# A change to a kernel

A Trainium2 kernel in raw Bass. Each change is traced through the code before it is run; then its result is given, and at the end why.

## The inputs

From the reference program:

~~~python
kernel_name = 'mk_flamingo_gated_d1_seqx_r8_0f966a'
~~~

The reference program's inputs, by name, type and shape:

~~~text
x: float32 [8, 256, 128]
ctx_1024: float32 [8, 64, 128]
g_xattn: float32 [1]
g_ffn: float32 [1]
L0_xattn_Wq: float32 [128, 128]
L0_xattn_Wkv: float32 [128, 256]
L0_xattn_Wout: float32 [128, 128]
L0_xattn_bout: float32 [128]
L0_ffn_Wg: float32 [128, 8]
L0_ffn_bg: float32 [8]
L0_ffn_W1: float32 [8, 128, 512]
L0_ffn_W2: float32 [8, 128, 512]
L0_ffn_W3: float32 [8, 512, 128]
~~~

## The kernel

This version passes the check below. Parts that the changes do not touch are left out, as marked.

~~~python
import concourse.bass as bass
from concourse import mybir
from contextlib import ExitStack
def flamingo_gated_block(nc, x, ctx, g_xattn, g_ffn, wq, wk, wv, wout, bout, wg, bg, w1, w2, w3,
                         slots_dram, answers_dram, out):
    fp32, bf16 = mybir.dt.float32, mybir.dt.bfloat16
    i32, u32 = mybir.dt.int32, mybir.dt.uint32
    ALU = mybir.AluOpType
    ACT = mybir.ActivationFunctionType
    AX = mybir.AxisListType
    B, N, D = x.shape
    M = ctx.shape[1]
# ... lines 13 to 15 left out
    UNITS = 2 * B
    KEYS = M + N
    T = B * N
    TILES = T // 128
    GROUPS = ((0, 1), (1, 1), (2, 2), (4, 2), (6, 2))
    GROUP_OF = [g for g, (_, n) in enumerate(GROUPS) for _ in range(n)]
    STORES = B // 2
    E, _, H = w1.shape
    HC = H // 128
    TOPK = 2
# ... lines 26 to 37 left out
    ROW = D + 2
# ... lines 39 to 43 left out
    with es:
        def sb(name, shape, dt=fp32):
            return es.enter_context(nc.sbuf_tensor(name, shape, dt))
        def sem(name):
            return es.enter_context(nc.semaphore(name))
        PS = es.enter_context(nc.psum_tensor("PS", [128, 8, 512], fp32))
        xs = sb("xs", [128, TILES, D])
# ... lines 51 to 56 left out
        wqs = sb("wqs", [128, D])
        wks = sb("wks", [128, D])
        wvs = sb("wvs", [128, D])
        wos = sb("wos", [128, D])
        bb = sb("bb", [128, D])
        minus = sb("minus", [1, KEYS], bf16)
        wgs = sb("wgs", [128, E])
        bg2 = sb("bg2", [128, 2, E])
# ... lines 65 to 68 left out
        ident = sb("ident", [128, 128])
# ... lines 70 to 76 left out
        iotak = sb("iotak", [128, 4, E], u32)
# ... lines 78 to 83 left out
        mv2 = sb("mv2", [128, 2, 2, 2])
        veps2 = sb("veps2", [128, 2, 2])
        rstd2 = sb("rstd2", [128, 2, 2])
# ... lines 87 to 91 left out
        rows = sb("rows", [128, B, TOPK, 2, ROW])
        lg = sb("lg", [128, 2, E])
        top = sb("top", [128, 2, 8])
        topi = sb("topi", [128, 2, 8], u32)
        oh = sb("oh", [128, 4, E], bf16)
        base = sb("base", [128, 2, E])
        e01 = sb("e01", [128, 2])
        s01 = sb("s01", [128, 2])
        invert2 = sb("invert2", [128, 2])
# ... lines 101 to 106 stand in the diff
        xn = [ptf[:, o + 2 * D * i:o + 2 * D * i + 2 * D].rearrange("p (t d) -> p t d", d=D) for i in range(2)]
        o += 4 * D
        ctxs = ptf[:, o:o + 4 * D].rearrange("p (t d) -> p t d", d=D)
        rowsf = rows[:, :, :, :, :].rearrange("p b k t c -> p (b k t c)")
        rest = [work[:, 0:N + KEYS]] + [rowsf[:, (N + KEYS) * i:(N + KEYS) * (i + 1)] for i in range(B - 1)]
        rq = [v[:, 0:N] for v in rest]
        rk = [v[:, N:N + KEYS] for v in rest]
        att = work[:, 0:4 * D].rearrange("p (a m v c) -> p a m v c", a=2, v=2, m=2 * UP)
        ots = work[:, 2 * N:4 * N].rearrange("p (a n) -> p a n", a=2)
        attT = work[:, 4 * N:5 * N]
        h2t = work[:, 5 * N:6 * N]
        def keys_of(r, g):
            b0, n = GROUPS[g]
            return kst[r, b0 * PAIRS * KEYS:(b0 + n) * PAIRS * KEYS].rearrange("p (g b k) -> p g b k", g=PAIRS, b=n)
        def queries_of(r, g):
            b0, n = GROUPS[g]
# ... lines 123 to 129 left out
        ex = room(E * ST_TILES * ROW).rearrange("p (e s c) -> p e s c", e=E, s=ST_TILES)
# ... lines 131 to 133 left out
        yr = room(2 * ST_TILES * D).rearrange("p (a s d) -> p a s d", a=2, s=ST_TILES)
# ... lines 135 to 142 left out
        def vplaces(p0, p1, b, chunk, n):
            v = vp[p0:p1, (b * 3 + chunk) * 2 * PAIRS * VB:(b * 3 + chunk + n) * 2 * PAIRS * VB]
            return bass.AP(tensor=v.tensor, offset=v.offset,
                           ap=[v.ap[0], [2 * VB, n * PAIRS], [VB + HD + 1, 2], [1, HD]])
        def vones(p0, p1, b, chunk, par, n):
            v = vp[p0:p1, (b * 3 + chunk) * 2 * PAIRS * VB + par * VB + 9 * par + HD:
                   (b * 3 + chunk) * 2 * PAIRS * VB + par * VB + 9 * par + HD + 1]
            return bass.AP(tensor=v.tensor, offset=v.offset,
                           ap=[v.ap[0], [3 * 2 * PAIRS * VB, B - b], [2 * VB, n * PAIRS]])
        w_in = sem("w_in")
        x_in = [sem(f"x_in{g}") for g in range(len(GROUPS))]
# ... lines 154 to 158 left out
        fixed_in = [sem(f"fixed_in{g}") for g in range(len(GROUPS))]
        consts = sem("consts")
# ... lines 161 to 164 left out
        stat = sem("stat")
        eps_added = sem("eps_added")
        rstd_ready = sem("rstd_ready")
# ... lines 168 to 184 left out
        stack_in = [sem(f"stack_in{g}") for g in range(len(GROUPS))]
# ... lines 186 to 198 left out
        att_done = sem("att_done")
# ... lines 200 to 202 left out
        x1_done = sem("x1_done")
        tanh_done = sem("tanh_done")
        h2_ready = sem("h2_ready")
        h2T_ready = sem("h2T_ready")
        h2T_done = sem("h2T_done")
        lg_ready = sem("lg_ready")
        route = sem("route")
        top_ready = sem("top_ready")
        oh_ready = sem("oh_ready")
        e01_done = sem("e01_done")
        pos_ready = sem("pos_ready")
        wts_done = sem("wts_done")
        picked = sem("picked")
# ... lines 216 to 221 stand in the diff
        ex_in = [sem(f"ex_in{e}") for e in range(E)]
        xT_ready = sem("xT_ready")
        xT_done = sem("xT_done")
        h_ready = sem("h_ready")
        gate_done = sem("gate_done")
# ... lines 227 to 229 left out
        yo_ready = sem("yo_ready")
        last_ready = sem("last_ready")
        yr_done = sem("yr_done")
        added = sem("added")
        stored = sem("stored")
# ... lines 235 to 241 stand in the diff
        AT_S1 = -2 * SL
        AT_MAX = -2 * SL + 2
        AT_MT = -SL + 4
        AT_MROW = -SL + 5
        AT_S2 = 0
        AT_EXP = 1
        AT_SEL = (9, 17)
        AT_PV = tuple(SL + 5 + 2 * i for i in range(5))
        AT_OTS = SL + 15
        AT_OT = 2 * SL + 4
        AT_INV = 2 * SL + 5
        AT_NORM = 2 * SL + 6
        AT_ATTT = 2 * SL + 8
        AT_ATTC = 2 * SL + 10
        AT_PROJ = 2 * SL + 12
        AT_X1 = 2 * SL + 14
        AT_STAT = (2 * SL + 15, 3 * SL + 1)
        AT_RSTD = 3 * SL + 1
        AT_TOK = 3 * SL + 6
        AT_H2T = 3 * SL + 8
        AT_H2C = 3 * SL + 10
        AT_LG = 3 * SL + 12
        AT_TOP = (3 * SL + 14, 3 * SL + 15, 4 * SL + 1, 4 * SL + 3)
        AT_E01 = 4 * SL + 2
        AT_WTS = 4 * SL + 6
# ... lines 267 to 289 stand in the diff
        MISC = PS[:, 7, N:2 * N]
# ... lines 291 to 297 stand in the diff
            b = U // 2
            return GROUP_OF[b], b - GROUPS[GROUP_OF[b]][0], UP * (U % 2)
        places = nc.dram_tensor("places", (SLOTS, ROW), fp32, kind="Internal").ap()
        block = es.enter_context(nc.Block())
        def load_q(eng, g, par, r, landed):
            row = 64 * par + HD * r
            b0, n = GROUPS[g]
# ... lines 305 to 308 left out
        def load_k(eng, g, par, r, landed):
            row = 64 * par + HD * r
            b0, n = GROUPS[g]
# ... lines 312 to 336 left out
        def _(sp):
            def load_tokens(g):
                b0, n = GROUPS[g]
                sp.dma_start(xs[:, 2 * b0:2 * (b0 + n), :], x_tiles(x)[:, 2 * b0:2 * (b0 + n), :]).then_inc(x_in[g], 16)
# ... lines 341 to 346 left out
            for s, w in ((gx, g_xattn.partition_broadcast(128)), (gf, g_ffn.partition_broadcast(128)), (wgs, wg),
                         (bg2[:, 0, :], bg.partition_broadcast(128)), (bg2[:, 1, :], bg.partition_broadcast(128)),
# ... lines 349 to 353 left out
            def load_minus(g):
                b0, n = GROUPS[g]
                for par in range(2):
                    mn = minus[:, :]
                    sp.dma_start(kst[64 * par + QROW:64 * par + KROWS, b0 * PAIRS * KEYS:(b0 + n) * PAIRS * KEYS]
                                 .rearrange("p (a k) -> p a k", k=KEYS),
                                 bass.AP(tensor=mn.tensor, offset=mn.offset,
                                         ap=[mn.ap[0], [0, n * PAIRS], [1, KEYS]])).then_inc(fixed_in[g], 16)
            sp.wait_ge(consts, 4)
# ... lines 363 to 382 left out
            def store_tokens(g):
                sp.wait_ge(x1_done, 2 * g + 2)
                sp.dma_start(x_tiles(out)[:, 4 * g:4 * g + 4, :], xs[:, 4 * g:4 * g + 4, :]).then_inc(stored, 16)
# ... lines 386 to 407 left out
            sp.wait_ge(st_ready, 2 * UP * UNITS)
# ... lines 409 to 418 left out
            sp.wait_ge(added, 16 * ST_TILES * E)
        @block.gpsimd
        def _(pool):
            nc.gpsimd.memset(ident[:, :], 0.0).then_inc(consts, 1)
            pool.wait_ge(consts, 1)
            nc.gpsimd.affine_select(out=ident[:, :], in_=ident[:, :], compare_op=ALU.not_equal, fill=1.0, base=0,
                                    pattern=[[-1, 128]], channel_multiplier=1).then_inc(consts, 1)
            nc.gpsimd.memset(half[:, :], -0.5).then_inc(consts, 1)
            nc.gpsimd.memset(minus[:, :], -1.0).then_inc(consts, 1)
            def rstd_of(g):
                b0, n = GROUPS[g]
                t0, t1 = 2 * b0, 2 * (b0 + n)
                pool.wait_ge(stat, 2 * t1)
                nc.gpsimd.tensor_scalar(veps[:, t0:t1], mv[:, t0:t1, 1], 1.0, EPS, ALU.mult, ALU.add
                                        ).then_inc(eps_added, 1)
                pool.wait_ge(eps_added, g + 1)
                nc.gpsimd.tensor_tensor(rstd[:, t0:t1], veps[:, t0:t1], half[:, 0:t1 - t0], ALU.pow
                                        ).then_inc(rstd_ready, 1)
            def third_parts(b):
                pool.wait_ge(q2_done, b + 1)
                nc.gpsimd.tensor_tensor(qp[:, 2, b, :], rq[b], qp[:, 1, b, :], ALU.subtract).then_inc(q3_done, 1)
                pool.wait_ge(k2_done, b + 1)
                nc.gpsimd.tensor_tensor(kp[:, 2, b, :], rk[b], kp[:, 1, b, :], ALU.subtract).then_inc(k3_done, 1)
            rstd_of(0)
            nc.gpsimd.memset(qmask[:, :], 0.0).then_inc(consts, 1)
            nc.gpsimd.memset(ones[:, :], 1.0).then_inc(consts, 1)
            nc.gpsimd.memset(kmask[:, :], BEYOND).then_inc(consts, 1)
            nc.gpsimd.memset(blank[:, :, :], 0.0).then_inc(consts, 1)
            rstd_of(1)
            pool.wait_ge(consts, 8)
            def masks(p0, step):
                qv, kv = qmask[p0:p0 + 64, :], kmask[p0:p0 + 64, :]
                nc.gpsimd.affine_select(out=qv, in_=qv, compare_op=ALU.not_equal, fill=(EVEN, ODD)[step], base=step,
                                        pattern=[[-1, 128]], channel_multiplier=2).then_inc(consts, 1)
                nc.gpsimd.affine_select(out=kv, in_=kv, compare_op=ALU.is_ge, fill=(NEXT, 0.0)[step], base=step - 2,
                                        pattern=[[1, 128]], channel_multiplier=-2).then_inc(consts, 1)
# ... lines 455 to 463 left out
            pool.wait_ge(consts, 10)
            masks(0, 1)
            pool.wait_ge(consts, 12)
            masks(64, 0)
            pool.wait_ge(consts, 14)
            masks(64, 1)
            pool.wait_ge(consts, 16)
# ... lines 471 to 476 left out
            nc.gpsimd.affine_select(out=tri[:, :], in_=ones[:, :], compare_op=ALU.is_ge, fill=0.0, base=0,
                                    pattern=[[1, 128]], channel_multiplier=-1).then_inc(consts, 1)
            nc.gpsimd.iota(iotak[:, :, :].bitcast(i32), pattern=[[0, 4], [1, E]], base=0, channel_multiplier=0
                           ).then_inc(consts, 1)
            nc.gpsimd.memset(invert2[:, :], -1.0).then_inc(consts, 1)
            nc.gpsimd.iota(base[:, 0, :], pattern=[[T, E]], base=-1, channel_multiplier=0,
                           allow_small_or_imprecise_dtypes=True).then_inc(consts, 1)
            nc.gpsimd.memset(lastrow[:, :], 0.0).then_inc(consts, 1)
# ... lines 485 to 490 stand in the diff
            pool.wait_ge(k2_done, B)
            for b in range(2, B):
                third_parts(b)
            pool.wait_ge(q3_done, B)
            pool.wait_ge(k3_done, B)
            nc.gpsimd.iota(rows[:, :, :, :, D:D + 1].rearrange("p b k t c -> p (b k t) c").bitcast(i32),
                           pattern=[[2 * 128, B], [0, TOPK], [128, 2], [0, 1]], base=0,
                           channel_multiplier=1).then_inc(consts, 1)
            pool.wait_ge(small_in, 16 * 10)
            pool.wait_ge(tanh_done, 1)
            nc.gpsimd.tensor_scalar(bb[:, :], bb[:, :], tgx[:, 0:1], None, ALU.mult).then_inc(bias_scaled, 1)
            def add_bias(b):
# ... lines 503 to 506 left out
                xv = xs[:, 2 * b:2 * b + 2, :]
                nc.gpsimd.tensor_tensor(xv, xv, bass.AP(tensor=bv.tensor, offset=bv.offset,
                                                        ap=[bv.ap[0], [0, 2], [1, D]]), ALU.add
                                        ).then_inc(bias_added, 1)
            def clear_slots(e):
                if e == 0:
                    pool.wait_ge(consts, N_CONSTS)
# ... lines 514 to 522 left out
                nc.gpsimd.affine_select(out=mid, in_=mid, compare_op=ALU.is_ge, fill=0.0, base=0,
                                        pattern=[[0, UP], [1, 128]], channel_multiplier=-1).then_inc(sel_done, 1)
            def norm_batch(b):
                pool.wait_ge(stat, S_STAT + 4 * (b + 1))
                nc.gpsimd.tensor_scalar(veps2[:, b % 2, :], mv2[:, b % 2, :, 1], 1.0, EPS, ALU.mult, ALU.add
                                        ).then_inc(eps_added, 1)
# ... lines 529 to 534 stand in the diff
                                                rstd2[:, b % 2, t:t + 1], -1.0, ALU.mult, ALU.mult)
                c.then_inc(rstd_ready, 1)
            def weights(b):
                pool.wait_ge(e01_done, b + 1)
                nc.gpsimd.tensor_scalar(s01[:, :], e01[:, :], 1.0, 1.0, ALU.mult, ALU.add).then_inc(wts_done, 1)
                pool.wait_ge(wts_done, S_WTS * b + 1)
                nc.gpsimd.tensor_tensor(rows[:, b, 0, :, D + 1], s01[:, :], invert2[:, :], ALU.pow).then_inc(wts_done, 1)
                pool.wait_ge(wts_done, S_WTS * b + 2)
                nc.gpsimd.tensor_tensor(rows[:, b, 1, :, D + 1], e01[:, :], rows[:, b, 0, :, D + 1], ALU.mult
                                        ).then_inc(wts_done, 1)
            def send_rows(b, n):
                k, t = n // 2, n % 2
                if n == 0:
# ... lines 548 to 554 stand in the diff
                        ap=dest[:, b % 2, 2 * t + k:2 * t + k + 1], axis=0),
                    in_=rows[:, b, k, t, :], in_offset=None,
                    bounds_check=SLOTS - 1, oob_is_err=False).then_inc(sent[b % 2], 16)
            for tick in range(-1, UNITS + 7):
                for slot in range(SL):
                    if slot == 4 and tick + 1 in BATCHES:
                        add_bias(tick + 1)
                    if slot == 5 and 0 <= tick < E // 2:
                        clear_slots(2 * tick)
                        clear_slots(2 * tick + 1)
# ... lines 565 to 581 stand in the diff
                    pool.wait_ge(stored, 16 * STORES)
                else:
                    pool.wait_ge(added, 16 * ST_TILES * e)
                for s in range(ST_TILES):
                    pool.wait_ge(yr_done, ST_TILES * e + s + 1)
                    n = 128 if s < ST_TILES - 1 else LAST
                    nc.gpsimd.indirect_dma_start(
                        out=tokens, out_offset=bass.IndirectOffsetOnAxis(
                            ap=ex[0:n, e, s, D:D + 1].bitcast(u32), axis=0),
                        in_=yr[0:n, e % 2, s, :], in_offset=None,
                        bounds_check=T - 1, oob_is_err=False, compute_op=ALU.add).then_inc(added, 16)
        @block.scalar
        def _(act):
# ... lines 595 to 597 left out
            act.dma_start(xs[:, 4:8, :], x_tiles(x)[:, 4:8, :]).then_inc(x_in[2], 16)
# ... lines 599 to 602 left out
            nc.scalar.copy(vp[:, v0:].rearrange("p (a c) -> p a c", a=16),
                           bass.AP(tensor=zv.tensor, offset=zv.offset, ap=[zv.ap[0], [0, 16], [1, nz]])
                           ).then_inc(vp_zeroed, 1)
            act.wait_ge(ctxT_ready, 1)
            nc.scalar.copy(hcat[:, :, 0:M], PS[:, 7, :].rearrange("p (b m) -> p b m", m=M)).then_inc(ctxT_done, 1)
            def tokens_turned(b):
                act.wait_ge(tr_ready, b + 1)
                nc.scalar.copy(hcat[:, b, M:KEYS], PS[:, b % 2, 0:N]).then_inc(hT_ready, 1)
            tokens_turned(0)
            tokens_turned(1)
            for b in range(B):
                act.wait_ge(q_ready, b + 1)
                nc.scalar.copy(qp[:, 0, b, :], PS[:, 2 + b % 2, 0:N]).then_inc(q1_done, 1)
                act.wait_ge(k_ready, b + 1)
                nc.scalar.copy(kp[:, 0, b, :], PS[:, 4 + b % 2, 0:KEYS]).then_inc(k1_done, 1)
# ... lines 618 to 620 left out
                v = PS[:, 6 + b % 2, :]
                nc.scalar.copy(vplaces(0, 128, b, 0, 2), v[:, 0:256].rearrange("p (g q d) -> p g q d", q=2, d=HD))
                nc.scalar.copy(vplaces(64, 128, b, 2, 1),
                               PS[64:128, 6 + b % 2, 256:384].rearrange("p (g q d) -> p g q d", q=2, d=HD)
# ... lines 625 to 638 left out
            def exponentials(U, h):
# ... lines 640 to 643 left out
                nc.scalar.activation(pt[:, U % 2, h, :], PS[:, 4 + h % 2, :], ACT.Exp, scale=SCALE
                                     ).then_inc(exp_done, 1)
            def values_out(V):
                act.wait_ge(pv_done, V + 1)
                if V == 0:
                    act.wait_ge(q3_done, B)
                    act.wait_ge(k3_done, B)
                if V >= 2:
                    act.wait_ge(oT_ready, V - 1)
                nc.scalar.copy(ots[:, V % 2, :], O).then_inc(ot_done, 1)
            def attention_out(b):
# ... lines 655 to 657 left out
                nc.scalar.copy(attT, MISC).then_inc(attT_done, 1)
            def tokens_turned_again(b):
                act.wait_ge(h2T_ready, b + 1)
                nc.scalar.copy(h2t, MISC).then_inc(h2T_done, 1)
            def tokens_out(b):
                act.wait_ge(rstd_ready, len(GROUPS) + 2 * b + 2)
                for i in range(2):
                    xv = xs[:, 2 * b + i, :]
                    c = nc.scalar.activation(rows[:, b, :, i, 0:D],
                                             bass.AP(tensor=xv.tensor, offset=xv.offset, ap=[xv.ap[0], [0, TOPK], [1, D]]),
                                             ACT.Identity, scale=rstd2[:, b % 2, i:i + 1],
                                             bias=shift2[:, b % 2, i:i + 1])
                c.then_inc(h2_ready, 1)
# ... lines 671 to 676 left out
                c.then_inc(e01_done, 1)
            for tick in range(-1, UNITS + 7):
                for slot in range(SL):
                    for h in range(2 * UP):
                        if (U := due(tick, slot, AT_EXP + 4 * (h // 2) + h % 2)) in EVERY:
# ... lines 682 to 696 stand in the diff
            def tokens_in(e):
                act.wait_ge(xT_ready, e + 1)
                if e >= 2:
                    act.wait_ge(h_ready, HC * (e - 1))
                nc.scalar.copy(xT[:, e % 2, :], PS[:, e % 2, 0:CAP]).then_inc(xT_done, 1)
            def answers_copied(e):
# ... lines 703 to 705 left out
                nc.scalar.copy(yT, PS[:, 6, 0:CAP]).then_inc(yT_done, 1)
            tokens_in(0)
            for e in range(E):
                for c in range(HC):
# ... lines 710 to 712 left out
                    if c == HC - 1 and e + 1 < E:
# ... lines 714 to 717 left out
                    nc.scalar.activation(gate[:, n % 2, :], PS[:, 2 + n % 2, 0:CAP], ACT.Silu).then_inc(gate_done, 1)
        @block.vector
        def _(dve):
            nc.vector.memset(zeros[:, :], 0.0).then_inc(zeros_set, 1)
            nc.vector.memset(vp[:, 0:B // 2 * VBLKS * VB], 0.0).then_inc(vp_zeroed, 1)
            def stats_of(g):
                b0, n = GROUPS[g]
                t0, t1 = 2 * b0, 2 * (b0 + n)
                dve.wait_ge(x_in[g], 16)
                if g >= 1:
                    dve.wait_ge(stat, 2 * t0)
                for t in range(t0, t1):
                    nc.vector.bn_stats(stats[:, t - t0, :], xs[:, t, :]).then_inc(stat, 1)
                for t in range(t0, t1):
                    dve.wait_ge(stat, t0 + t + 1)
                    nc.vector.bn_aggr(mv[:, t, :], stats[:, t - t0, :]).then_inc(stat, 1)
            def norm_tokens(b):
                dve.wait_ge(rstd_ready, GROUP_OF[b] + 1)
                if b >= 2:
                    dve.wait_ge(tr_ready, b - 1)
                for i in range(2):
                    t = 2 * b + i
                    c = nc.vector.tensor_scalar(xn[b % 2][:, i, :], xs[:, t, :], mv[:, t, 0:1], rstd[:, t:t + 1],
                                                ALU.subtract, ALU.mult)
                c.then_inc(xn_ready, 1)
            def parts(b):
                dve.wait_ge(q1_done, b + 1)
                nc.vector.tensor_tensor(rq[b], PS[:, 2 + b % 2, 0:N], qp[:, 0, b, :], ALU.subtract
                                        ).then_inc(rq_done, 1)
                dve.wait_ge(k1_done, b + 1)
                nc.vector.tensor_tensor(rk[b], PS[:, 4 + b % 2, 0:KEYS], kp[:, 0, b, :], ALU.subtract
# ... lines 749 to 760 left out
            nc.vector.tensor_copy(identb[:, :], ident[:, :]).then_inc(cast, 1)
# ... lines 762 to 768 left out
            def maxima(U, p):
# ... lines 770 to 774 left out
                nc.vector.tensor_reduce(mxb[:, U % 2, 0, :, p], PS[:, a:a + 2, 0:192], axis=AX.X, op=ALU.max)
                nc.vector.tensor_reduce(mxb[:, U % 2, 1, :, p], PS[:, a:a + 2, 192:512], axis=AX.X,
                                        op=ALU.max).then_inc(max_done, 1)
            def invert(V):
                dve.wait_ge(oT_ready, V + 1)
                nc.vector.reciprocal(rec[:, :, :, :], OT[:, :, :, HD:2 * HD + 2:HD + 1]).then_inc(rec_done, 1)
            def normalize(V):
                b = V // 2
                dve.wait_ge(rec_done, V + 1)
                if b >= 2 and V % 2 == 0:
                    dve.wait_ge(attT_ready, b - 1)
                rv = rec[:, :, :, :]
                nc.vector.tensor_tensor(
                    att[:, b % 2, :, V % 2, :].rearrange("p m (q d) -> p m q d", q=2),
                    PS[:, 7, 0:N].rearrange("p (m c) -> p m c", c=VW)[:, :, 0:2 * HD + 2]
                    .rearrange("p m (q d) -> p m q d", q=2)[:, :, :, 0:HD],
                    bass.AP(tensor=rv.tensor, offset=rv.offset, ap=[rv.ap[0], [2, 2 * UP], [1, 2], [0, HD]]),
                    ALU.mult).then_inc(att_done, 1)
            def tokens_norm(b, step):
                base = S_STAT + 4 * b
                if step == 0:
# ... lines 796 to 799 left out
                    v = xs[:, 2 * b:2 * b + 2, :]
                    nc.vector.scalar_tensor_tensor(v, MISC.rearrange("p (t d) -> p t d", t=2), tgx[:, 0:1], v,
                                                   ALU.mult, ALU.add).then_inc(x1_done, 1)
                if step == 1:
                    dve.wait_ge(x1_done, b + 1)
                    for i in range(2):
                        nc.vector.bn_stats(stats[:, i, :], xs[:, 2 * b + i, :]).then_inc(stat, 1)
                if step == 2:
                    for i in range(2):
                        dve.wait_ge(stat, base + i + 1)
# ... lines 810 to 818 stand in the diff
                        dve.wait_ge(e01_done, b)
                    for t in range(2):
                        c = nc.vector.max(top[:, t, :], lg[:, t, :])
                    c.then_inc(top_ready, 1)
                if step == 2:
                    dve.wait_ge(top_ready, b + 1)
                    for t in range(2):
                        c = nc.vector.max_index(topi[:, t, :], top[:, t, :], lg[:, t, :])
                    c.then_inc(route, 1)
                if step == 3:
                    if b == 0:
                        dve.wait_ge(consts, N_CONSTS)
                    dve.wait_ge(route, r + 2)
# ... lines 832 to 834 left out
                    nc.vector.tensor_tensor(oh[:, :, :].rearrange("p (t k) e -> p t k e", k=TOPK),
                                            iotak[:, :, :].rearrange("p (t k) e -> p t k e", k=TOPK),
                                            bass.AP(tensor=iv.tensor, offset=iv.offset,
                                                    ap=[iv.ap[0], [8, 2], [1, TOPK], [0, E]]),
                                            ALU.is_equal).then_inc(oh_ready, 1)
            def destinations(b, step):
                if step == 0:
# ... lines 842 to 844 left out
                    nc.vector.tensor_tensor(ohp[:, :, :].rearrange("p (t k) e -> p t k e", k=TOPK),
                                            bass.AP(tensor=pv.tensor, offset=pv.offset,
                                                    ap=[pv.ap[0], [E, 2], [0, TOPK], [1, E]]),
                                            oh[:, :, :].rearrange("p (t k) e -> p t k e", k=TOPK),
                                            ALU.mult).then_inc(picked, 1)
                    nc.vector.tensor_copy(base[:, (b + 1) % 2, :], pv[:, 1, :]).then_inc(base_ready, 1)
                if step == 1:
                    dve.wait_ge(picked, b + 1)
                    if b >= 2:
# ... lines 854 to 878 stand in the diff
                dve.wait_ge(gate_done, n + 1)
                nc.vector.tensor_tensor(hid[:, e % 2, c, :], PS[:, 4 + n % 2, 0:CAP], gate[:, n % 2, :],
                                        ALU.mult).then_inc(hid_done, 1)
            def weighted(e):
                if e < E - 1:
# ... lines 884 to 886 left out
                for s in range(ST_TILES):
                    n = 128 if s < ST_TILES - 1 else LAST
                    if e == E - 1:
                        dve.wait_ge(last_ready, s + 1)
                    answers = PS[0:n, 7, 128 * s:128 * s + D] if e < E - 1 else PS[0:n, s % 2, 0:D]
                    nc.vector.tensor_scalar(yr[0:n, e % 2, s, :], answers,
                                            ex[0:n, e, s, D + 1:D + 2], tgf[0:n, 0:1], ALU.mult, ALU.mult
                                            ).then_inc(yr_done, 1)
            for e in range(E):
# ... lines 896 to 899 left out
            weighted(E - 1)
        @block.tensor
        def _(pe):
            def transpose(src, n, bank):
                for i in range(n):
                    c = nc.tensor.transpose(PS[:, bank, 128 * i:128 * i + 128], src[:, i, :], ident[:, :])
                return c
# ... lines 907 to 911 left out
            pe.wait_ge(consts, 2)
# ... lines 913 to 918 left out
            for b in range(B):
# ... lines 920 to 922 left out
                nc.tensor.matmul(PS[:, 2 + b % 2, 0:N], wqs[:, :], hcat[:, b, M:KEYS], start=True, stop=True
# ... lines 924 to 926 left out
                nc.tensor.matmul(PS[:, 4 + b % 2, 0:KEYS], wks[:, :], hcat[:, b, :], start=True, stop=True
# ... lines 928 to 930 left out
                for i, k0 in enumerate((0, 128, 192)):
                    c = nc.tensor.matmul(PS[:, 6 + b % 2, 128 * i:128 * i + 128], hcat[:, b, k0:k0 + 128], wvs[:, :],
# ... lines 933 to 936 left out
            def keep_active(bank, n):
                ov = ones[:, :]
                for _ in range(n):
                    nc.tensor.matmul(PS[:, bank, :], ones[:, :],
                                     bass.AP(tensor=ov.tensor, offset=ov.offset, ap=[ov.ap[0], [0, 4], [1, 128]]),
                                     start=True, stop=True)
            def scores(U, p):
# ... lines 944 to 951 left out
                for par in range(2):
                    heads.append((PS[:, a + par, :], slice(64 * par, 64 * par + QROW), slice(64 * par, 64 * par + 64)))
# ... lines 954 to 959 left out
                for bank, _, h in heads:
                    mk = kmask[h, :]
                    dst = bank[:, 64:192]
                    c = nc.tensor.matmul(bass.AP(tensor=dst.tensor, offset=dst.offset,
                                                 ap=[dst.ap[0], [320, 2], [1, 128]]),
                                         qmask[h, :],
                                         bass.AP(tensor=mk.tensor, offset=mk.offset, ap=[mk.ap[0], [0, 2], [1, 128]]),
                                         start=False, stop=True)
                c.then_inc(s_ready, 1)
            def scores_t(U, p, par):
# ... lines 970 to 977 left out
                for k0, (c0, c1, q0) in zip((0, 128, 192), PT_COLS):
                    c = nc.tensor.matmul(PS[:, 4 + par, c0:c1], keys_of(r, gp)[:, g0 + p, i, k0:k0 + 128],
                                         queries_of(r, gp)[:, g0 + p, i, q0:N], start=True, stop=True)
                c.then_inc(st_ready, 1)
            def values(V, step):
                b, g0 = V // 2, UP * (V % 2)
                if step == 0:
                    pe.wait_ge(sel_done, 4 * V + 3)
                if step == 2:
                    pe.wait_ge(sel_done, 4 * V + 4)
                if step == 0:
                    if V >= 1:
                        pe.wait_ge(ot_done, V)
                    pe.wait_ge(mrow_done, min(V + 3, UNITS))
                chunk = step // 2
                c0, c1, q0 = PT_COLS[chunk]
                for par in ((0,), (1,), (0,), (1,), (0, 1))[step]:
                    for j in range(UP):
                        c = nc.tensor.matmul(O[VW * j:VW * j + VW, q0:N], vblock(b, chunk, g0 + j, par),
                                             pt[:, V % 2, 2 * j + par, c0:c1],
                                             start=(chunk == 0 and par == 0), stop=(chunk == 2 and par == 1))
                if step == 4:
# ... lines 1000 to 1011 left out
                                         start=True, stop=True)
                c.then_inc(mT_ready, 1)
            def turn_values(V):
                pe.wait_ge(ot_done, V + 1)
                if V >= 1:
# ... lines 1017 to 1025 stand in the diff
                                            ident[:, :])
                c.then_inc(oT_ready, 1)
            def turn_attention(b):
                pe.wait_ge(att_done, 2 * b + 2)
                for t in range(2):
                    c = nc.tensor.transpose(MISC[:, 128 * t:128 * t + 128],
                                            att[:, b % 2, UP * t:UP * t + UP, :, :].rearrange("p m v c -> p (m v c)"),
                                            ident[:, :])
                c.then_inc(attT_ready, 1)
            def project(b):
                pe.wait_ge(attT_done, b + 1)
                if b == 0:
                    pe.wait_ge(small_in, 16 * 10)
                for t in range(2):
                    c = nc.tensor.matmul(MISC[:, 128 * t:128 * t + 128], attT[:, 128 * t:128 * t + 128], wos[:, :],
# ... lines 1041 to 1055 stand in the diff
                if b == 0:
                    pe.wait_ge(consts, N_CONSTS)
                pe.wait_ge(oh_ready, b + 1)
                if b >= 1:
                    pe.wait_ge(base_ready, b)
                if b < LATE:
                    pe.wait_ge(x1_done, b + 2)
                elif b == LATE:
                    pe.wait_ge(max_done, UP * UNITS)
# ... lines 1065 to 1073 left out
            pe.wait_ge(consts, 16)
            pe.wait_ge(cast, 1)
            pe.wait_ge(v_done, B - 1)
            keep_active(6, 6)
            pe.wait_ge(rq_done, B)
            pe.wait_ge(rk_done, B)
            for tick in range(-2, UNITS + 7):
                for slot in range(SL):
                    for p in range(UP):
                        if (U := due(tick, slot, AT_S2 + 4 * p)) in EVERY:
                            scores_t(U, p, 0)
                        if p == 1 and (U := due(tick, slot, AT_MT)) in EVERY:
                            maxima_t(U)
                        if (U := due(tick, slot, AT_S1 + 4 * p)) in EVERY:
                            scores(U, p)
                        if (U := due(tick, slot, AT_S2 + 4 * p)) in EVERY:
                            scores_t(U, p, 1)
                    if tick <= 0 and slot % 4 == 0:
                        if tick == -2 and slot == 0:
                            pe.wait_ge(v_done, B)
                        keep_active(7, 2)
# ... lines 1095 to 1115 stand in the diff
            keep_active(1, 10)
            pe.wait_ge(halfway, 2)
            keep_active(1, 12)
            def turn(e):
                pe.wait_ge(ex_in[e], 32)
                if e >= 2:
                    pe.wait_ge(xT_done, e - 1)
                for s in range(ST_TILES):
                    n = 128 if s < ST_TILES - 1 else LAST
                    c = nc.tensor.transpose(PS[:, e % 2, 128 * s:128 * s + n], ex[0:n, e, s, 0:D], ident[0:n, 0:n])
                c.then_inc(xT_ready, 1)
            def up(e, c):
# ... lines 1128 to 1133 left out
                nc.tensor.matmul(PS[:, 2 + n % 2, 0:CAP], w1s[:, e % 2, 128 * c:128 * c + 128], xT[:, e % 2, :],
                                 start=True, stop=True)
                nc.tensor.matmul(PS[:, 4 + n % 2, 0:CAP], w2s[:, e % 2, 128 * c:128 * c + 128], xT[:, e % 2, :],
                                 start=True, stop=True).then_inc(h_ready, 1)
            def down(e):
# ... lines 1139 to 1142 left out
                for c in range(HC):
                    m = nc.tensor.matmul(PS[:, 6, 0:CAP], w3s[:, e % 2, c, :], hid[:, e % 2, c, :],
                                         start=(c == 0), stop=(c == HC - 1))
                m.then_inc(yT_ready, 1)
            def turn_back(e):
# ... lines 1148 to 1150 left out
                for s in range(ST_TILES):
                    n = 128 if s < ST_TILES - 1 else LAST
                    m = nc.tensor.transpose(PS[0:n, 7, 128 * s:128 * s + D], yT[:, 128 * s:128 * s + n], ident[:, :])
                m.then_inc(yo_ready, 1)
            def down_last():
                e = E - 1
                pe.wait_ge(w3_in[e % 2], 16 * (e // 2 + 1))
                pe.wait_ge(hid_done, HC * (e + 1))
                for s in range(ST_TILES):
# ... lines 1160 to 1162 left out
                    for c in range(HC):
                        m = nc.tensor.matmul(PS[0:n, s % 2, 0:D], hid[:, e % 2, c, 128 * s:128 * s + n],
# ... lines 1165 to 1168 left out
            for e in range(E):
                for c in range(1, HC):
                    if c == HC - 1 and e + 1 < E:
# ... lines 1172 to 1175 left out
                if e + 1 < E:
# ... lines 1177 to 1207 left out
~~~

## The check

Each version is built for the chip and then run in the instruction-level simulator with its race detector on. The run must end, and the outputs must be finite and agree with the reference within bounds. A version can fail by a data race, a semaphore race, a deadlock, NaN or inf, wrong values, a read of memory that it has not written, or a refusal by the build. The simulator fills memory that was never written with NaN and refuses most reads of bytes that still belong to an earlier tile.

## Change 1, to the kernel above

~~~diff
--- before.py
+++ after.py
@@ -101,6 +101,8 @@
         ohp = sb("ohp", [128, 4, E])
         dest = sb("dest", [128, 2, 4], u32)
         pace = sb("pace", [128, 2])
+        less1 = sb("less1", [128, 128])
+        wsum = sb("wsum", [128, E])
         ptf = pt[:, 1, :, :].rearrange("p b c -> p (b c)")
         hcat = ptf[:, 0:B * KEYS].rearrange("p (b k) -> p b k", k=KEYS)
         o = B * KEYS
@@ -216,6 +218,10 @@
         base_ready = sem("base_ready")
         dest_ready = sem("dest_ready")
         halfway = sem("halfway")
+        sums_ready = sem("sums_ready")
+        sums_done = sem("sums_done")
+        centred = sem("centred")
+        last_rows = sem("last_rows")
         sent = [sem(f"sent{i}") for i in range(2)]
         wx_in = [sem(f"wx_in{i}") for i in range(2)]
         w3_in = [sem(f"w3_in{i}") for i in range(2)]
@@ -235,7 +241,7 @@
         S_ROUTE = 2
         S_WTS = 3
         S_STAT = 2 * TILES
-        N_CONSTS = 24
+        N_CONSTS = 25
         EVERY, BATCHES = range(UNITS), range(B)
         SL = 16
         BY_ACT = 4
@@ -267,23 +273,42 @@
         AT_POS = 5 * SL + 1
         AT_DEST = (5 * SL + 2, 5 * SL + 3)
         AT_SENT = (5 * SL + 6, 5 * SL + 8, 5 * SL + 14, 5 * SL + 22)
-        LATE = B - 2
-        LATE_POS = 4 * SL + 5
-        LATE_DEST = (4 * SL + 7, 4 * SL + 8)
-        LATE_SENT = ((4 * SL + 9, 4 * SL + 10, 4 * SL + 20, 4 * SL + 21),
-                     (4 * SL + 9, 4 * SL + 10, 4 * SL + 11, 4 * SL + 12))
+        LATE, RAW = B - 3, B - 2
+        T15, T16, T17, T18 = (SL * (UNITS + i) for i in range(-1, 3))
+        END_PV = ((T16,), (T16 + 1,), (T16 + 2,), (T16 + 3,), (T16 + 3,))
+        END_OTS = (T16 + 5,)
+        END_OT = (T16 + 2, T16 + 7)
+        END_INV = (T16 + 3, T16 + 8)
+        END_NORM = (T16 + 4, T16 + 9)
+        END_ATTT = (T16 + 13,)
+        END_ATTC = (T16 + 14,)
+        END_PROJ = (T16 + 15,)
+        END_X1 = (T17,)
+        END_STAT = ((T17 + 1,), (T17 + 2,))
+        END_RSTD = (T17 + 3,)
+        END_TOK = (T16 + 8, None)
+        END_ROWS = T17 + 13
+        END_H2T = (T15 + 15, T17 + 2)
+        END_H2C = (T16 + 1, T17 + 4)
+        END_LG = (T16 + 2, T17 + 6)
+        END_TOP = ((T16 + 7, T17 + 8), (T16 + 7, T17 + 9), (T16 + 10, T17 + 10), (T16 + 10, T17 + 11))
+        END_E01 = (T16 + 11, T17 + 12)
+        END_WTS = (T16 + 13, T17 + 14)
+        END_POS = (T15 + 5, T16 + 12, T17 + 13)
+        END_DEST = ((T15 + 7, T16 + 13, T17 + 14), (T15 + 8, T16 + 14, T17 + 15))
+        END_SENT = ((T15 + 8, T16 + 14, T18), (T15 + 8, T16 + 14, T18), (T15 + 12, T16 + 15, T18 + 1),
+                    (T16 + 3, T17 + 4, T18 + 1))
         def due(tick, slot, at):
             n = SL * tick + slot - at
             return n // SL if n % SL == 0 else None
-        def batch_due(tick, slot, at, late_at=None):
+        def at_end(tick, slot, end, n):
+            return [n - len(end) + i for i, at in enumerate(end) if at == SL * tick + slot]
+        def units_due(tick, slot, at, end=()):
             U = due(tick, slot, at)
-            if U in EVERY and U % 2 and (late_at is None or U // 2 < LATE):
-                return U // 2
-            if late_at is not None:
-                U = due(tick, slot, late_at)
-                if U in EVERY and U % 2 and U // 2 >= LATE:
-                    return U // 2
-            return None
+            return [V for V in (U,) if V in range(UNITS - len(end))] + at_end(tick, slot, end, UNITS)
+        def batches_due(tick, slot, at, end=()):
+            U = due(tick, slot, at)
+            return [V // 2 for V in (U,) if V in range(2 * (B - len(end))) and V % 2] + at_end(tick, slot, end, B)
         O = PS[:, 6, 0:N]
         MT = PS[0:2 * UP, 6, N:2 * N]
         OT = PS[:, 7, 0:N].rearrange("p (t j c) -> p t j c", t=2, j=UP)
@@ -291,7 +316,11 @@
         LOGITS = PS[:, 7, 0:2 * E].rearrange("p (t e) -> p t e", e=E)
         POS = PS[:, 7, 2 * E:4 * E].rearrange("p (t e) -> p t e", e=E)
         POS_LATE = PS[:, 0, 0:2 * E].rearrange("p (t e) -> p t e", e=E)
+        LOGITS_LATE = PS[:, 0, 2 * E:4 * E].rearrange("p (t e) -> p t e", e=E)
+        SUMS = PS[:, 0, 4 * E:5 * E]
         PT_COLS = ((64, 320, 0), (320, 512, 64), (0, 64, 192))
+        def logits_at(b):
+            return LOGITS_LATE if b >= RAW else LOGITS
         def positions_at(b):
             return POS_LATE if b >= LATE else POS
         def place(U):
@@ -485,6 +514,7 @@
             pool.wait_ge(consts, 21)
             nc.gpsimd.affine_select(out=lastrow[:, :], in_=lastrow[:, :], compare_op=ALU.not_equal, fill=1.0,
                                     base=-127, pattern=[[0, 128]], channel_multiplier=1).then_inc(consts, 1)
+            nc.gpsimd.memset(less1[:, :], -1.0).then_inc(consts, 1)
             nc.gpsimd.iota(blank[:, :, D:D + 1].bitcast(i32), pattern=[[0, CLEAR], [0, 1]], base=NEVER,
                            channel_multiplier=0).then_inc(consts, 1)
             pool.wait_ge(rk_done, B)
@@ -529,6 +559,8 @@
                 pool.wait_ge(eps_added, len(GROUPS) + b + 1)
                 nc.gpsimd.tensor_tensor(rstd2[:, b % 2, :], veps2[:, b % 2, :], half[:, 0:2], ALU.pow
                                         ).then_inc(rstd_ready, 1)
+                if b == B - 1:
+                    return
                 pool.wait_ge(rstd_ready, len(GROUPS) + 2 * b + 1)
                 for t in range(2):
                     c = nc.gpsimd.tensor_scalar(shift2[:, b % 2, t:t + 1], mv2[:, b % 2, t, 0:1],
@@ -548,7 +580,10 @@
                     if b == 0:
                         pool.wait_ge(dram_zero, 16 * E)
                     pool.wait_ge(dest_ready, b + 1)
-                    pool.wait_ge(h2_ready, b + 1)
+                    if b < B - 1:
+                        pool.wait_ge(h2_ready, b + 1)
+                    else:
+                        pool.wait_ge(last_rows, 1)
                     pool.wait_ge(wts_done, S_WTS * (b + 1))
                 nc.gpsimd.indirect_dma_start(
                     out=places, out_offset=bass.IndirectOffsetOnAxis(
@@ -565,17 +600,15 @@
                     for i in range(2):
                         if (U := due(tick, slot, AT_SEL[i])) in EVERY:
                             select(U, i)
-                    if (b := batch_due(tick, slot, AT_RSTD)) in BATCHES:
+                    for b in batches_due(tick, slot, AT_RSTD, END_RSTD):
                         norm_batch(b)
-                    if (b := batch_due(tick, slot, AT_WTS)) in BATCHES:
+                    for b in batches_due(tick, slot, AT_WTS, END_WTS):
                         weights(b)
                     for n in range(4):
-                        for late in LATE_SENT:
-                            b = batch_due(tick, slot, AT_SENT[n], late[n])
-                            if b in BATCHES and LATE_SENT[max(b - LATE, 0)] is late:
-                                send_rows(b, n)
-                                if b == B - 1 and n % 2:
-                                    nc.gpsimd.memset(pace[:, n // 2:n // 2 + 1], 0.0).then_inc(halfway, 1)
+                        for b in batches_due(tick, slot, AT_SENT[n], END_SENT[n]):
+                            send_rows(b, n)
+                            if b == B - 1 and n % 2:
+                                nc.gpsimd.memset(pace[:, n // 2:n // 2 + 1], 0.0).then_inc(halfway, 1)
             tokens = out.rearrange("b n d -> (b n) d")
             for e in range(E):
                 if e == 0:
@@ -682,15 +715,15 @@
                             exponentials(U, h)
                     if (U := due(tick, slot, AT_MROW)) in EVERY:
                         maxima_row(U)
-                    if (U := due(tick, slot, AT_OTS)) in EVERY:
+                    for U in units_due(tick, slot, AT_OTS, END_OTS):
                         values_out(U)
-                    if (b := batch_due(tick, slot, AT_ATTC)) in BATCHES:
+                    for b in batches_due(tick, slot, AT_ATTC, END_ATTC):
                         attention_out(b)
-                    if (b := batch_due(tick, slot, AT_TOK)) in BATCHES:
+                    for b in batches_due(tick, slot, AT_TOK, END_TOK):
                         tokens_out(b)
-                    if (b := batch_due(tick, slot, AT_H2C)) in BATCHES:
+                    for b in batches_due(tick, slot, AT_H2C, END_H2C):
                         tokens_turned_again(b)
-                    if (b := batch_due(tick, slot, AT_E01)) in BATCHES:
+                    for b in batches_due(tick, slot, AT_E01, END_E01):
                         second_exponentials(b)
                         if b == B - 1:
                             nc.scalar.activation(gate[:, 0, 0:1], tgf[:, :], ACT.Silu)
@@ -810,9 +843,22 @@
                         nc.vector.bn_aggr(mv2[:, b % 2, i, :], stats[:, i, :]).then_inc(stat, 1)
             def top_two(b, step):
                 r = S_ROUTE * b
-                if step == 0:
+                if step == 0 and b < RAW:
                     dve.wait_ge(lg_ready, b + 1)
                     nc.vector.tensor_tensor(lg[:, :, :], LOGITS, bg2[:, :, :], ALU.add).then_inc(route, 1)
+                if step == 0 and b >= RAW:
+                    dve.wait_ge(lg_ready, b + 1)
+                    dve.wait_ge(sums_done, 1)
+                    for t in range(2):
+                        c = nc.vector.scalar_tensor_tensor(lg[:, t, :], wsum[:, :], mv2[:, b % 2, t, 0:1],
+                                                           LOGITS_LATE[:, t, :], ALU.mult, ALU.add)
+                    c.then_inc(centred, 1)
+                    dve.wait_ge(centred, b - RAW + 1)
+                    dve.wait_ge(rstd_ready, len(GROUPS) + 2 * b + 1)
+                    for t in range(2):
+                        c = nc.vector.scalar_tensor_tensor(lg[:, t, :], lg[:, t, :], rstd2[:, b % 2, t:t + 1],
+                                                           bg2[:, t, :], ALU.mult, ALU.add)
+                    c.then_inc(route, 1)
                 if step == 1:
                     dve.wait_ge(route, r + 1)
                     if b >= 1:
@@ -854,25 +900,40 @@
                         dve.wait_ge(sent[b % 2], 16 * 4 * (b // 2))
                     nc.vector.tensor_reduce(dest[:, b % 2, :], ohp[:, :, :], axis=AX.X, op=ALU.max
                                             ).then_inc(dest_ready, 1)
+            def last_tokens():
+                b = B - 1
+                dve.wait_ge(rstd_ready, len(GROUPS) + 2 * b + 1)
+                for i in range(2):
+                    xv = xs[:, 2 * b + i, :]
+                    c = nc.vector.tensor_scalar(rows[:, b, :, i, 0:D],
+                                                bass.AP(tensor=xv.tensor, offset=xv.offset,
+                                                        ap=[xv.ap[0], [0, TOPK], [1, D]]),
+                                                mv2[:, b % 2, i, 0:1], rstd2[:, b % 2, i:i + 1], ALU.subtract, ALU.mult)
+                c.then_inc(last_rows, 1)
             for tick in range(-2, UNITS + 7):
                 for slot in range(SL):
                     for p in range(UP):
                         if (U := due(tick, slot, AT_MAX + 4 * p)) in EVERY:
                             maxima(U, p)
-                    if (U := due(tick, slot, AT_INV)) in EVERY:
+                    if SL * tick + slot == T15:
+                        dve.wait_ge(sums_ready, 1)
+                        nc.vector.tensor_copy(wsum[:, :], SUMS).then_inc(sums_done, 1)
+                    for U in units_due(tick, slot, AT_INV, END_INV):
                         invert(U)
-                    if (U := due(tick, slot, AT_NORM)) in EVERY:
+                    for U in units_due(tick, slot, AT_NORM, END_NORM):
                         normalize(U)
-                    if (b := batch_due(tick, slot, AT_X1)) in BATCHES:
+                    for b in batches_due(tick, slot, AT_X1, END_X1):
                         tokens_norm(b, 0)
                     for step in range(2):
-                        if (b := batch_due(tick, slot, AT_STAT[step])) in BATCHES:
+                        for b in batches_due(tick, slot, AT_STAT[step], END_STAT[step]):
                             tokens_norm(b, step + 1)
                     for step in range(4):
-                        if (b := batch_due(tick, slot, AT_TOP[step])) in BATCHES:
+                        for b in batches_due(tick, slot, AT_TOP[step], END_TOP[step]):
                             top_two(b, step)
+                    if SL * tick + slot == END_ROWS:
+                        last_tokens()
                     for step in range(2):
-                        if (b := batch_due(tick, slot, AT_DEST[step], LATE_DEST[step])) in BATCHES:
+                        for b in batches_due(tick, slot, AT_DEST[step], END_DEST[step]):
                             destinations(b, step)
             def gated(e, c):
                 n = HC * e + c
@@ -1017,9 +1078,9 @@
                     pe.wait_ge(att_done, V)
                 if V % 2 == 0 and V >= 2:
                     pe.wait_ge(x1_done, V // 2)
-                if V % 2 == 0 and V >= 4:
+                if V % 2 == 0 and 2 <= V // 2 < LATE + 2:
                     pe.wait_ge(base_ready, V // 2 - 1)
-                if V % 2 and V >= 3:
+                if V % 2 and 1 <= V // 2 < RAW + 1:
                     pe.wait_ge(route, S_ROUTE * ((V - 3) // 2) + 1)
                 for t in range(2):
                     c = nc.tensor.transpose(PS[:, 7, 128 * t:128 * t + 128], ots[:, V % 2, 128 * t:128 * t + 128],
@@ -1041,15 +1102,22 @@
                                          start=True, stop=True)
                 c.then_inc(y_ready, 1)
             def turn_tokens(b):
-                pe.wait_ge(h2_ready, b + 1)
-                pe.wait_ge(att_done, min(2 * b + 3, UNITS))
+                if b < RAW:
+                    pe.wait_ge(h2_ready, b + 1)
+                    pe.wait_ge(att_done, 2 * b + 3)
+                else:
+                    pe.wait_ge(x1_done, b + 1)
                 for t in range(2):
-                    c = nc.tensor.transpose(MISC[:, 128 * t:128 * t + 128], rows[:, b, 0, t, 0:D], ident[:, :])
+                    tokens = rows[:, b, 0, t, 0:D] if b < RAW else xs[:, 2 * b + t, :]
+                    c = nc.tensor.transpose(MISC[:, 128 * t:128 * t + 128], tokens, ident[:, :])
                 c.then_inc(h2T_ready, 1)
             def logits(b):
                 pe.wait_ge(h2T_done, b + 1)
+                if b == B - 1:
+                    pe.wait_ge(route, S_ROUTE * (b - 1) + 1)
+                    pe.wait_ge(base_ready, b)
                 for t in range(2):
-                    c = nc.tensor.matmul(LOGITS[:, t, :], h2t[:, 128 * t:128 * t + 128], wgs[:, :],
+                    c = nc.tensor.matmul(logits_at(b)[:, t, :], h2t[:, 128 * t:128 * t + 128], wgs[:, :],
                                          start=True, stop=True)
                 c.then_inc(lg_ready, 1)
             def positions(b):
@@ -1095,21 +1163,24 @@
                     if UNITS - 2 <= tick < UNITS + 3 and slot % 4 == 0:
                         if tick == UNITS - 2 and slot == 0:
                             pe.wait_ge(max_done, UP * UNITS)
-                        keep_active(1, 2)
+                        if SL * tick + slot != T16 + 4:
+                            keep_active(1, 2)
+                        if tick == UNITS - 2 and slot == 0:
+                            nc.tensor.matmul(SUMS, less1[:, :], wgs[:, :], start=True, stop=True).then_inc(sums_ready, 1)
                     for step in range(5):
-                        if (V := due(tick, slot, AT_PV[step])) in EVERY:
+                        for V in units_due(tick, slot, AT_PV[step], END_PV[step]):
                             values(V, step)
-                    if (V := due(tick, slot, AT_OT)) in EVERY:
+                    for V in units_due(tick, slot, AT_OT, END_OT):
                         turn_values(V)
-                    if (b := batch_due(tick, slot, AT_ATTT)) in BATCHES:
+                    for b in batches_due(tick, slot, AT_ATTT, END_ATTT):
                         turn_attention(b)
-                    if (b := batch_due(tick, slot, AT_PROJ)) in BATCHES:
+                    for b in batches_due(tick, slot, AT_PROJ, END_PROJ):
                         project(b)
-                    if (b := batch_due(tick, slot, AT_H2T)) in BATCHES:
+                    for b in batches_due(tick, slot, AT_H2T, END_H2T):
                         turn_tokens(b)
-                    if (b := batch_due(tick, slot, AT_LG)) in BATCHES:
+                    for b in batches_due(tick, slot, AT_LG, END_LG):
                         logits(b)
-                    if (b := batch_due(tick, slot, AT_POS, LATE_POS)) in BATCHES:
+                    for b in batches_due(tick, slot, AT_POS, END_POS):
                         positions(b)
             keep_active(1, 12)
             pe.wait_ge(halfway, 1)
~~~

### Trace

1. The diff, hunk by hunk.
- Buffers: `less1` [128,128] and `wsum` [128,E] in SBUF.
- Semaphores: `sums_ready`, `sums_done`, `centred`, `last_rows`.
- `N_CONSTS` goes from 24 to 25, matched by one new memset of `less1`.
- The `END_*` tables retime the last units and batches. `LATE` = B-3 and `RAW` = B-2. `units_due` and `batches_due` return lists.
- PSUM: `LOGITS_LATE` and `SUMS` in bank 0, beside `POS_LATE`.
- Pool: `norm_batch` returns early for the last batch, `send_rows` waits on `last_rows`.
- DVE: a late form of `top_two`, a `wsum` copy, `last_tokens`.
- PE: the waits of `turn_values`, `turn_tokens` and `logits` change. `turn_tokens` reads `xs` for b >= RAW. A `SUMS` matmul is added.

2. Numbers. GROUPS cover 8 batches, so B=8, UNITS=16, RAW=6, LATE=5. Two 128-row tiles per batch give N=256. SL=16, so T15=240, T16=256, T17=272, T18=288. MISC is bank 7 columns 256 to 511; OT is bank 7 columns 0 to 255.

3. Is `less1` written before PE reads it? PE runs `positions(0)` at 16+81=97, with `pe.wait_ge(consts, N_CONSTS)`, now 25. The `SUMS` matmul comes at 224. The printed constants waits on Pool stop at 21, before the new memset. Closed.

4. Is bank 0 free for `SUMS`? The matmul follows `pe.wait_ge(max_done, UP * UNITS)`, so every maximum has been read. The DVE copy at 240 waits `sums_ready`. The next PE write in bank 0 is `positions(5)` at 245, behind `oh_ready` 6, which DVE raises at 176+67=243, after the copy in its FIFO. Closed.

5. Arithmetic of the late logits. `less1` is -1, so `SUMS` is minus the column sum of `wgs`. Then (wsum*mean + x·w)*rstd + bg equals the normalised logits. The second pass reads `lg` after `dve.wait_ge(centred, b - RAW + 1)`. Each `scalar_tensor_tensor` has one PSUM tensor at most. `last_tokens` gives (x-mean)*rstd, the same value `tokens_out` gives. The missing `shift2` for b=7 has no reader, because `END_TOK` holds None for it. Counts on `rstd_ready`: b=7 waits for 5+14+1=20, reached by its single increment. All sound.

6. Bank 0 between `destinations(5)` and `logits(6)`. DVE reads `POS_LATE` at 247. `logits(6)` at 258 waits `h2T_done` 7, which follows `h2T_ready` 7, which follows `x1_done` 7. DVE raises that at 208+46=254, later in its queue than 247. Ordered. `logits(7)` waits `route` 13 and `base_ready` 7, which covers both b=6 reads.

7. Bank 7 around `turn_tokens(6)`, at T15+15=255. It now waits only `x1_done` 7. Earlier readers: `normalize(13)` at 246 and x1 at 254, both on DVE and behind that semaphore. ACT's copy of attention (at 250) was waited by `project(6)`. So the write to MISC is safe.

8. Who reads that MISC result, and what does PE write next in bank 7? ACT runs `tokens_turned_again(6)` at T16+1=257: `nc.scalar.copy(h2t, MISC).then_inc(h2T_done, 1)`. PE at T16+2=258 runs, in code order, `values(15, 2)`, then `turn_values(14)` (first entry of `END_OT`), and only later in the same slot `logits(6)`. The wait `pe.wait_ge(h2T_done, b + 1)` stands in `logits`, so it comes after `turn_values(14)`. Does something inside `turn_values(14)` cover ACT's read?

9. Its waits with V=14:
- `ot_done` >= 15. ACT raises it in `values_out(14)` at 224+31=255, ahead of the copy at 257, so it says nothing about the copy.
- `att_done` >= 14, raised by `normalize(13)` at 246.
- `x1_done` >= 7, raised at 254, before `turn_tokens(6)` itself.
- `base_ready`: 2 <= 7 < LATE+2=7 is false, so there is no wait.
- `route`: V is even, no wait.
None follows the ACT copy.

10. Do earlier PE waits cover it indirectly? `values(15, 0)` at 256 waits `sel_done` 63, `ot_done` 15 and `mrow_done` 16. `values(15, 2)` waits `sel_done` 64. The selects of unit 15 stand on Pool at 249 and 257. They need its exponentials, on ACT at 241 to 246. Pool's sends and weights for b=5 rest on `h2_ready` 6 (ACT 230) and `e01_done` 6 (ACT 242). `mrow_done` for unit 15 comes from ACT at 240-11=229. All lie before 257 in ACT's queue. `values(15, 1)` prints no wait. No path leads from the h2t copy to `turn_values(14)`.

11. Compare the ordinary spacing. `turn_tokens(b)` sits at 32b+72, the copy at 32b+74, `logits` at 32b+76, and the next `turn_values(2b+3)` at 32b+84. There `logits` holds PE until the copy ends. `turn_values(2b+2)` at 32b+68 precedes the turn. For b=6 the new tables put it between the turn and `logits`.

12. Is the overlap a conflict? PE writes bank 7 columns 0 to 255 on all 128 partitions; ACT reads columns 256 to 511 on all 128. The bytes differ, so values alone would survive a byte-only view. The Trainium skill's PSUM page says a TensorE write and a ScalarE read in one bank and quadrant collide even at disjoint columns, and asks for guards by bank. That is a bank conflict nothing orders.

13. Remaining places. `turn_values(15)` at 263 follows `logits(6)`, so the copy is done; it waits `att_done` 15, covering `normalize(14)` at 260. `turn_attention(7)` at 269 waits `att_done` 16. `turn_tokens(7)` at 274 waits `x1_done` 8, and nothing writes bank 7 before `logits(7)`. Destinations of b=7 wait `sent[1]` 192, met by batches 1, 3 and 5, whose last send is at T16+3. No cycle appears.

14. Weighing. The arithmetic, constants and bank 0 are ordered. The one fault found is `turn_values(14)` writing bank 7 with no wait on `h2T_done` 7 while ACT may be reading MISC there. The forecast is a race report on PSUM bank 7; the residual doubt is whether the detector reports disjoint columns whose instructions happen not to overlap in time.

Verdict before the run: it fails with a data race (chance of passing: 17 in 100).

### Result

The version failed with a data race.

~~~text
PsumBankConflict: PSUM bank conflict (core 0): PE WRITE(PS) and the earlier Activation READ(PS) both use PSUM bank 7, partitions 0-31, and nothing orders them: the earlier instruction is Activation instruction #258 and engine PE is only synchronized with Activation instructions through #257.
Prior Instruction I-1522 : ACT TensorCopy wait:S[h2T_ready]>=7 out=[dt.float32@work_set+1280:[[1728, 128], [1, 256]]] in=[dt.float32@PS_set+3840:[[4096, 128], [1, 256]]]  update:S[h2T_done]++1
Current Instruction I-4359 :  PE Matmult wait:S[x1_done]>=7 out=[dt.float32@PS_set+3584:[[4096, 128], [1, 128]]] in=[dt.float32@ident_set:[[128, 128], [1, 128]], dt.float32@work_set+512:[[1728, 128], [1, 128]]] start_tensor_calc=True stop_tensor_calc=True is_transpose=True tile_size=(128, 128) tile_position=(0, 0) 
~~~

## Trying a fix

Steps 8 to 12 found it: I-4359 is the transpose of `turn_values(14)`, I-1522 the `h2t` copy, ACT #258; PE knows ACT through #257. It needs `h2T_done` 7. Separately, late `top_two` reads `mv2` without waiting for the Vector engine's own `bn_aggr`; it needs `stat`.

~~~diff
--- before.py
+++ after.py
@@ -850,4 +850,5 @@
                     dve.wait_ge(lg_ready, b + 1)
                     dve.wait_ge(sums_done, 1)
+                    dve.wait_ge(stat, S_STAT + 4 * (b + 1))
                     for t in range(2):
                         c = nc.vector.scalar_tensor_tensor(lg[:, t, :], wsum[:, :], mv2[:, b % 2, t, 0:1],
@@ -1079,4 +1080,6 @@
                 if V % 2 == 0 and V >= 2:
                     pe.wait_ge(x1_done, V // 2)
+                if V % 2 == 0 and V // 2 > RAW:
+                    pe.wait_ge(h2T_done, V // 2)
                 if V % 2 == 0 and 2 <= V // 2 < LATE + 2:
                     pe.wait_ge(base_ready, V // 2 - 1)
~~~

For V=14 PE now waits `h2T_done` 7, raised by the very copy named in the message. That copy needs only `h2T_ready` 7, which PE raised at 255, so no cycle forms. The `stat` waits, 60 and 64, are met by `bn_aggr` instructions earlier in the same queue, and later increments follow them. Bank 0 and the later bank 7 turns stay ordered. The remaining doubt lies in left-out lines and faults hidden behind the first report. Chance of passing: 85 in 100.

The patched version passed the check.

The run confirms that the patched version passes the check; it was not run on a chip. Waiting for `h2T_done` 7 cures the bank fault and gives up only `turn_values(14)` running beside the copy. The `stat` wait was not tested alone. For batch 7 no other printed wait ahead of the read covers `bn_aggr`; for batch 6 it adds nothing, because `normalize(14)` already waits for `rec_done` 15, raised by an instruction behind `bn_aggr` in the same queue.

## Why change 1 failed

The rule that decides is in the Trainium skill's PSUM page: two engines may not touch one bank and quadrant at once, reads and disjoint columns included. Before the change, `logits(b)` held PE for `h2T_done` ahead of the next `turn_values`.

A chip is exposed too: if the two accesses overlap, the page gives `PSUM_COLLISION` and mostly wrong data for the reader, here `h2t`. That was not run.

The `mv2` read falls under another rule, from the VectorE page: a later instruction of the same engine that reads a fresh result as its scalar operand should have a completion wait or an explicit drain, since the DRAIN that follows every op does not make it safe. The page measured stale reads between consecutive instructions, and found none with one instruction in between. For batch 7 one other instruction stands between each `bn_aggr` and the read of its mean, so a stale read on a chip is not shown here. Before the change Pool read these statistics, behind its own `stat` wait, and no printed VectorE line took them as an operand. No run reported this second fault.

The trace in hindsight. The forecast was right. Steps 8 and 9 and the conclusion of step 10 decided it: no wait before `turn_values(14)` covers the ACT copy.

Step 5 is false in "All sound". The first late `scalar_tensor_tensor` reads `mv2` with waits only on `lg_ready` and `sums_done`, and `logits` depends on `x1_done`, not `stat`. For batch 7 `bn_aggr` stands at 274 and this read at 280, with no DVE instruction scheduled between. The patched version adds `dve.wait_ge(stat, S_STAT + 4 * (b + 1))`. Step 14 repeats the error where it counts the arithmetic as ordered.

Step 3 is also wrong that the printed constants waits on Pool stop at 21: `clear_slots` prints `pool.wait_ge(consts, N_CONSTS)`. That wait stands after the new memset in Pool's code, so the conclusion of step 3 holds.

Step 10 ends the exponentials of unit 15 too early. `VB + HD + 1` in `vplaces` against `9 * par` in `vones` makes `HD` 8, and the shape of `att` then makes `UP` 4, so the eight exponentials stand at 241 to 254. All still lie before the copy at 257, so the conclusion of step 10 holds.

The result settles step 14's doubt about columns: disjoint columns are reported where nothing orders the two instructions. The message does not say whether they overlapped in time.

To carry over. When a retimed schedule moves an access to a PSUM bank ahead of a wait that used to cover it, list every access of another engine to that bank and quadrant, reads and writes, other columns included, and find what orders each one. Also check that a completion wait, its own or an earlier one in the queue, or an explicit drain covers each new same-engine read of a freshly written result.
